# A change to a kernel

A Trainium2 kernel in Tile for eight cores. Each change is traced through the code before it is run; then its result is given, and at the end why.

## The inputs

From the reference program:

~~~python
kernel_name = 'mk_prb_d2_jaxref_r4_4f7185'
~~~

The reference program's inputs, by name, type and shape, before any split over the cores:

~~~text
L0_attn_x: bfloat16 [16, 512, 256]
L0_attn_Wq: bfloat16 [1024, 256]
L0_attn_Wk: bfloat16 [1024, 256]
L0_attn_Wv: bfloat16 [1024, 256]
L0_attn_Wa: bfloat16 [1024, 256]
L0_attn_ba: bfloat16 [1024]
L0_attn_Wb: bfloat16 [16, 256]
L0_attn_bb: bfloat16 [16]
L0_attn_Wg: bfloat16 [1024, 256]
L0_attn_Wo: bfloat16 [256, 1024]
L0_attn_qcw: bfloat16 [1024, 1, 4]
L0_attn_qcb: bfloat16 [1024]
L0_attn_kcw: bfloat16 [1024, 1, 4]
L0_attn_kcb: bfloat16 [1024]
L0_attn_vcw: bfloat16 [1024, 1, 4]
L0_attn_vcb: bfloat16 [1024]
L0_attn_ln_w: bfloat16 [64]
L0_attn_ln_b: bfloat16 [64]
L0_ffn_W_base: bfloat16 [256, 256]
L0_ffn_b_base: bfloat16 [256]
L0_ffn_gate_W: bfloat16 [10, 256]
L0_ffn_gate_b: bfloat16 [10]
L0_ffn_lora_down: bfloat16 [10, 4, 256]
L0_ffn_lora_up: bfloat16 [10, 256, 4]
L1_attn_w_qkv: bfloat16 [256, 768]
L1_attn_b_qkv: bfloat16 [768]
L1_attn_w_out: bfloat16 [256, 256]
L1_attn_b_out: bfloat16 [256]
L1_ffn_kernel: bfloat16 [256, 256]
L1_ffn_bias: bfloat16 [256]
L1_ffn_a: bfloat16 [256, 16]
L1_ffn_b: bfloat16 [16, 256]
~~~

## The kernel

This version passes the check below. Parts that the changes do not touch are left out, as marked.

~~~python
import math
from contextlib import ExitStack
import ml_dtypes
import numpy as np
import concourse.bass as bass
import concourse.tile as tile
from concourse import mybir
from concourse.kernels.custom_comms.mesh import tile_mesh_allgather_device
BF = mybir.dt.bfloat16
F32 = mybir.dt.float32
ALU = mybir.AluOpType
ACT = mybir.ActivationFunctionType
AX = mybir.AxisListType
def input_shard_spec():
    return {"L0_attn_x": (("core_a", "core_b", "hbm"), None, None)}
def _constants():
# ... lines 17 to 35 left out
    c["ones"] = np.ones((128, 128))
    tt = np.arange(32)
    c["mask"] = np.concatenate([t[:, None] < tt[None, :], t[:, None] <= tt[None, :]], 1).astype(np.float32)
# ... lines 39 to 47 left out
    c["one16"] = (p % 32 == 16).astype(np.float32)[:, None]
    blk = np.zeros((128, 128), np.float32)
    for q in range(4):
        blk[32 * q:32 * q + 16, 32 * q + 16] = 1.0
    c["blk"] = blk
    off, cols, n = {}, [], 0
    for k, v in c.items():
        off[k] = (n, v.shape[1])
# ... lines 56 to 61 stand in the diff
    with ExitStack() as es:
        ctx = es.enter_context
        const = ctx(tc.tile_pool(name="const", bufs=1))
        keep = ctx(tc.tile_pool(name="keep", bufs=1))
        mm = nc.tensor.matmul
        tt = nc.vector.tensor_tensor
        tcopy = nc.vector.tensor_copy
        wpool = ctx(tc.tile_pool(name="wT", bufs=1))
        lnp = ctx(tc.tile_pool(name="lnp", bufs=3))
        act = tc.alloc_tile_pool(name="act", bufs=1)
        wtmp = tc.alloc_tile_pool(name="wtmp", bufs=1)
        psj = tc.alloc_tile_pool(name="psj", bufs=6, space=bass.MemoryType.PSUM)
        pss_ = tc.alloc_tile_pool(name="pss", bufs=2, space=bass.MemoryType.PSUM)
        def job_ps():
            return psj.tile([128, 512], F32, tag="j", name="j")
        def sm(dtype=F32, n=512):
            return pss_.tile([128, n], dtype, tag="s", name="s")
        arr, off = _constants()
        ctab = nc.inline_tensor(arr, name="ctab")
        cst = const.tile([128, arr.shape[1]], BF, name="cst")
        def C(k):
            o, n = off[k]
            return cst[:, o:o + n]
        ident = C("ident")
# ... lines 86 to 93 left out
        def natural(nm, q):
            nat = wtmp.tile([128, 8, 256], BF, name="nat", tag="nat", bufs=3)
# ... lines 96 to 110 left out
        cw = const.tile([128, 3, 8, 4], BF, name="cw")
        cb_bf = const.tile([128, 3, 8], BF, name="cb_bf")
        for i, nm in ((1, "k"), (2, "v"), (0, "q")):
# ... lines 114 to 117 left out
        cb = const.tile([128, 3, 8], F32, name="cb")
# ... lines 119 to 123 left out
        def transposed(nm, pool):
            dst = wT[nm] = pool.tile([128, 2, 1024], BF, name=f"{nm}T")
# ... lines 126 to 142 left out
        mv = lnp.tile([128, 8, 2], F32, name="mv", bufs=1)
# ... lines 144 to 146 left out
        for X in range(8):
            st = lnp.tile([128, 6], F32, tag="lnst", name="lnst")
# ... lines 149 to 160 left out
        for X in range(8):
            xf = lnp.tile([128, 256], F32, tag="xf", name="xf")
            nc.vector.tensor_scalar(xf[:], xb[:, X, :], mv[:, X, 0:1], rsx[:, X:X + 1], ALU.subtract, ALU.mult)
            xn = lnp.tile([128, 256], BF, tag="xn", name="xn")
# ... lines 165 to 174 left out
        def xl(X, k):
            return xnT[:, k, 2 * X:2 * X + 2].rearrange("p s c -> p (s c)")
        KQ = act.tile([128, 8, 16, 2, 2, 32], BF, name="KQ")
        VT = act.tile([128, 8, 16, 2, 32], BF, name="VT")
# ... lines 179 to 194 left out
        def conv(z, i, hp):
            dst = VT[:, hp] if i == 2 else KQ[:, hp, :, 1 if i == 0 else 0]
# ... lines 197 to 202 left out
        def load_small():
# ... lines 204 to 207 left out
            small = g["small"] = const.tile([66, 256], BF, name="small")
# ... lines 209 to 231 left out
            g["upT"] = wpool.tile([41, 256], BF, name="upT")
            q.dma_start(out=g["upT"][40:41, :], in_=ins["L0_ffn_b_base"].rearrange("(o e) -> o e", o=1))
            return g
        def small_weights(g):
            wbT = g["wbT"] = wpool.tile([128, 2, 256], BF, name="wbT")
            smT = g["smT"] = wpool.tile([128, 2, 66], BF, name="smT")
# ... lines 238 to 241 left out
                nc.tensor.transpose(ps[:, 512 + k * 128:512 + k * 128 + 66], g["small"][:, k * 128:(k + 1) * 128], ident[0:66, 0:66])
# ... lines 243 to 247 left out
            nc.vector.tensor_scalar(g["upT"][0:40, :], ps[0:40, 0:256], 0.25, None, ALU.mult)
        def small_proj(g):
# ... lines 250 to 255 left out
            smT = g["smT"]
            for half in range(2):
                ps = sm()
                for q in range(4):
                    X = half * 4 + q
# ... lines 261 to 281 left out
        def experts():
            lg = hlog[:, :, 40:50]
            m8 = wtmp.tile([128, 8, 8], F32, name="m8")
# ... lines 285 to 288 left out
            w12 = wtmp.tile([128, 8, 2], F32, name="w12")
# ... lines 290 to 292 left out
            e1 = wtmp.tile([128, 8, 10], F32, name="e1")
            tt(e1[:], lg, m8[:, :, 0:1].to_broadcast([128, 8, 10]), ALU.is_ge)
            e2 = wtmp.tile([128, 8, 10], F32, name="e2")
# ... lines 296 to 300 left out
            hw = wtmp.tile([128, 8, 10, 4], BF, name="hw")
# ... lines 302 to 308 left out
        def load_wo():
            natO = wtmp.tile([128, 2, 1024], BF, name="nat", tag="nat", bufs=3)
            for n in range(2):
                for u in range(2):
                    nc.sync.dma_start(out=natO[:, n].rearrange("p (h q u i) -> p u h q i", h=4, q=2, u=2)[:, u],
                                      in_=ins["L0_attn_Wo"].rearrange("(n p) (h u q i) -> n u p h q i", p=128, h=4, u=2, q=2)[n, u])
            return natO
        wo_w = wpool.tile([128, 8, 256], BF, name="wo_w")
        def prep_wo(natO):
            for half in range(2):
                ps = sm(BF, 1024)
                for q in range(4):
                    for n in range(2):
                        nc.tensor.transpose(ps[:, (q * 2 + n) * 128:(q * 2 + n + 1) * 128],
                                            natO[:, n, (half * 4 + q) * 128:(half * 4 + q + 1) * 128], ident)
                o4 = slice(half * 4, half * 4 + 4)
                nc.scalar.mul(wo_w[:, o4, :].rearrange("p a b -> p (a b)"), ps[:], 0.5)
        wq_n = keep.tile([128, 2, 768], BF, name="wq_n")
        wqk = keep.tile([128, 2, 2, 16, 32], BF, name="wqk")
        bq_row = keep.tile([1, 768], BF, name="bq_row")
        bqk = keep.tile([128, 2, 4], F32, name="bqk")
        VA = keep.tile([128, 8, 16, 32], BF, name="VA")
        wo_n = keep.tile([128, 4, 256], BF, name="wo_n")
# ... lines 332 to 337 stand in the diff
            q.dma_start(out=bq_row[:], in_=ins["L1_attn_b_qkv"].rearrange("(o e) -> o e", o=1))
            nc.gpsimd.memset(wo_n[:], 0.0)
            for h in range(4):
                q.dma_start(out=wo_n[32 * h:32 * h + 16], in_=ins["L1_attn_w_out"].rearrange("(g h d) c -> h d g c", h=4, d=16)[h])
            q.dma_start(out=fb[0:1, :], in_=ins["L1_attn_b_out"].rearrange("(o e) -> o e", o=1))
            q.dma_start(out=fb[1:2, :], in_=ins["L1_ffn_bias"].rearrange("(o e) -> o e", o=1))
            l1g["kn"] = wtmp.tile([128, 2, 256], BF, name="kn")
            q.dma_start(out=l1g["kn"][:], in_=ins["L1_ffn_kernel"].rearrange("(k p) c -> p k c", p=128))
            l1g["an"] = wtmp.tile([128, 2, 16], BF, name="an")
            q.dma_start(out=l1g["an"][:], in_=ins["L1_ffn_a"].rearrange("(k p) c -> p k c", p=128))
            l1g["bn"] = wtmp.tile([16, 256], BF, name="bn")
            q.dma_start(out=l1g["bn"][:], in_=ins["L1_ffn_b"][:, :])
            nc.gpsimd.memset(wqk[:], 0.0)
            for k in range(2):
                for c in range(2):
                    nc.gpsimd.tensor_copy(wqk[:, k, c, :, 0:16], wq_n[:, k, c * 256:(c + 1) * 256].rearrange("p (h d) -> p h d", d=16))
            bqt = wtmp.tile([128, 2, 4], BF, name="bqt")
            nc.gpsimd.memset(bqt[:], 0.0)
            for h in range(4):
                q.dma_start(out=bqt[32 * h:32 * h + 16], in_=ins["L1_attn_b_qkv"].rearrange("(c g h d) -> h d c g", c=3, g=4, h=4)[h, :, 0:2])
# ... lines 358 to 361 left out
        def quantize():
# ... lines 363 to 378 left out
            kq = wtmp.tile([128, 512], F32, name="kq")
# ... lines 380 to 386 left out
            aT = wtmp.tile([16, 256], BF, name="aT")
# ... lines 388 to 419 left out
        for j, (i, nm, hp) in enumerate(jobs):
# ... lines 421 to 429 left out
        ba_row, lnf, wbT, upT = g["ba"], g["lnf"], g["wbT"], g["upT"]
# ... lines 431 to 437 left out
        psp = tc.alloc_tile_pool(name="psp", bufs=4, space=bass.MemoryType.PSUM)
        pso_ = tc.alloc_tile_pool(name="pso", bufs=2, space=bass.MemoryType.PSUM)
        x1 = keep.tile([128, 8, 256], F32, name="x1")
        xn1c = keep.tile([128, 2, 16, 64], BF, name="xn1c")
        lp = tc.alloc_tile_pool(name="loop", bufs=2)
        eba = lp.tile([128, 512], F32, name="eba", bufs=1)
        ps = pso_.tile([128, 512], F32, tag="po", name="po_")
# ... lines 445 to 450 left out
        def po_(dtype=F32, n=512):
# ... lines 452 to 454 left out
        P = [dict() for _ in range(17)]
# ... lines 456 to 459 left out
        def prep_a(c):
            d = P[c]
            def f0():
                ps = d["t_a"] = pp()
                for k in range(2):
                    for par in range(2):
                        r = slice(par * 64, par * 64 + 64)
                        mm(ps[r, :], lhsT=xnT[:, k, c], rhs=wT["Wa"][:, k, par * 512:(par + 1) * 512], start=k == 0, stop=k == 1, skip_group_check=True)
            def f1():
                e = d["e"] = lp.tile([128, 512], F32, tag="e", name="e")
                nc.scalar.activation(e[:], d["t_a"][:], ACT.Exp, scale=-1.0)
                (nc.gpsimd if c > 2 else nc.vector).tensor_tensor(e[:], e[:], eba[:], ALU.mult)
            def f2():
                e = d["e"]
                sp = d["sp"] = lp.tile([128, 512], BF, tag="sp", name="sp", bufs=5)
                nc.scalar.activation(sp[:], e[:], ACT.Ln, bias=1.0)
                PE = d["PE"] = lp.tile([128, 512], BF, tag="PE", name="PE", bufs=4)
                bb = bta[:, c].unsqueeze(2).to_broadcast([128, 8, 64])
                nc.gpsimd.tensor_tensor(v8(e[:]), v8(e[:]), bb, ALU.mult)
                nc.gpsimd.tensor_tensor(v8(PE[:]), v8(e[:]), bb, ALU.add)
            return [f0, f1, f2]
        def prep_al(c):
            d = P[c - 1]
            def f0():
                pal = d["t_al"] = [pp(), pp()]
                for j, s in enumerate((P[c - 1]["sp"], P[c]["sp"])):
                    for par, b in quads:
                        r, q = rows(par, b)
                        mm(pal[b][par * 64:par * 64 + 64, :], lhsT=C("mhalf")[r, :], rhs=s[r, :], start=j == 0, stop=j == 1,
                           tile_position=(q, par * 64), skip_group_check=True)
            def f1():
                al = d["al"] = lp.tile([128, 2, 512], BF, tag="al", name="al", bufs=3)
                for b in range(2):
                    nc.scalar.activation(al[:, b], d["t_al"][b][:], ACT.Exp)
            return [f0, f1]
        def token_major(dst, src, rhs):
            for hp in range(8):
                for par, b in quads:
                    r, q = rows(par, b)
                    pr = slice(par * 64, par * 64 + 64)
                    mm(dst[r, hp * 64:(hp + 1) * 64], lhsT=src(pr, hp, b), rhs=rhs(pr, hp, b), start=hp == 0, stop=hp == 7,
                       tile_position=(par * 64, q), skip_group_check=True)
        def prep_k(c):
            d = P[c]
            def f0():
                d["t_k"] = pp()
                token_major(d["t_k"], lambda pr, hp, b: KQ[pr, hp, c, 0, b, :], lambda pr, hp, b: ident[pr, pr])
            def f1():
                Kt = d["Kt"] = lp.tile([128, 512], BF, tag="Kt", name="Kt", bufs=4)
                nc.scalar.copy(Kt[:], d["t_k"][:])
            return [f0, f1]
        def prep_g(c):
            d = P[c]
            def f0():
                d["t_g"] = pp()
                token_major(d["t_g"], lambda pr, hp, b: KQ[pr, hp, c, 0, b, :], lambda pr, hp, b: KQ[pr, hp, c, :, b, :])
            def f1():
                G = d["G"] = lp.tile([128, 8, 2, 32], BF, tag="G", name="G", bufs=4)
                tt(G[:].rearrange("p h c t -> p h (c t)"), v8(d["t_g"][:]), maskv, ALU.mult)
            return [f0, f1]
        def prep_px(c):
            d = P[c]
            def f0():
                d["t_x"] = pp()
                mm(d["t_x"][:], lhsT=C("m_px"), rhs=d["sp"][:], start=True, stop=True)
            def f1():
                d["iP"] = lp.tile([128, 512], BF, tag="iP", name="iP")
                nc.scalar.activation(d["iP"][:], d["t_x"][:], ACT.Exp, scale=-1.0)
            return [f0, f1]
        def prep_v(c):
            d = P[c]
            def f0():
                d["t_v"] = pp()
                token_major(d["t_v"], lambda pr, hp, b: VT[pr, hp, c, b, :], lambda pr, hp, b: ident[pr, pr])
            def f1():
                w0 = d["w0"] = lp.tile([128, 512], BF, tag="w0", name="w0", bufs=3)
                nc.vector.scalar_tensor_tensor(w0[:], d["t_v"][:], -64.0, d["iP"][:], ALU.mult, ALU.mult)
            return [f0, f1]
        def prep_po(c):
            d = P[c]
            def f0():
                d["t_o"] = pp()
                mm(d["t_o"][:], lhsT=C("m_po"), rhs=d["sp"][:], start=True, stop=True)
            def f1():
                Po = d["Po"] = lp.tile([128, 512], BF, tag="Po", name="Po", bufs=4)
                nc.scalar.activation(Po[:], d["t_o"][:], ACT.Exp)
# ... lines 546 to 548 left out
        def inter(z, c, kq, R, first, last):
            for b in range(2):
                for hp in range(8):
                    for par in range(2):
                        r, q = rows(par, b)
                        pr = slice(par * 64, par * 64 + 64)
                        mm(z[r, hp * 64:(hp + 1) * 64], lhsT=KQ[pr, hp, c, kq, b, :], rhs=R[pr, b, hp * 64:(hp + 1) * 64],
                           start=first and hp == 0, stop=last and hp == 7, tile_position=(par * 64, q), skip_group_check=True)
        def intra(z, G, kq, U, first, last):
            for hp in range(8):
                for par, b in quads:
                    r, q = rows(par, b)
                    mm(z[r, hp * 64:(hp + 1) * 64], lhsT=G[r, hp, kq, :], rhs=U[r, hp * 64:(hp + 1) * 64],
                       start=first and hp == 0, stop=last and hp == 7, tile_position=(q, q), skip_group_check=True)
        def scale(c, z):
            U = lp.tile([128, 512], BF, tag="U", name="U", bufs=4)
            nc.vector.scalar_tensor_tensor(U[:], z[:], -1.0, P[c]["PE"][:], ALU.mult, ALU.mult)
            return U
        def s_base(c):
            z = P[c]["z"] = zt()
            mm(z[:], lhsT=ident, rhs=P[c]["w0"][:], start=True, stop=False, skip_group_check=True)
        def s_first(c, R):
            d = P[c]
            if R is not None:
                inter(d["z"], c, 0, R, False, False)
            d["dU"] = d["U"] = scale(c, d["z"])
        def s_iter(c, it):
            d = P[c]
# ... lines 577 to 582 stand in the diff
        def s_r0(c, R):
            d = P[c]
            d["Rp"] = [pp(), pp()]
            if R is not None:
                for b in range(2):
                    mm(d["Rp"][b][:], lhsT=ident, rhs=R[:, b, :], start=True, stop=False, skip_group_check=True)
        def s_r1(c, R):
            d = P[c]
            for hp in range(8):
                for par, b in quads:
                    r, q = rows(par, b)
                    mm(d["Rp"][b][par * 64:par * 64 + 64, hp * 64:(hp + 1) * 64], lhsT=d["Kt"][r, hp * 64:(hp + 1) * 64],
                       rhs=d["U"][r, hp * 64:(hp + 1) * 64], start=R is None and hp == 0, stop=hp == 7,
                       tile_position=(q, par * 64), skip_group_check=True)
            Rn = d["R"] = lp.tile([128, 2, 512], BF, tag="Rn", name="Rn")
            for b in range(2):
                tt(Rn[:, b], d["Rp"][b][:], d["al"][:, b], ALU.mult)
        def s_o0(c, R):
            z = P[c]["zo"] = zt()
            if R is not None:
                inter(z, c, 1, R, True, False)
        def s_o1(c, R):
            d = P[c]
            def f0():
                intra(d["zo"], d["G"], 1, d["U"], R is None, True)
            def f1():
                o_t = d["o"] = lp.tile([128, 512], BF, tag="o", name="o")
                tt(o_t[:], d["zo"][:], d["Po"][:], ALU.mult)
            def f2():
                po = d["t_ot"] = psp.tile([128, 1024], BF, tag="pp", name="pp")
                for n in range(4):
                    nc.tensor.transpose(po[:, n * 128:(n + 1) * 128], d["o"][:, n * 128:(n + 1) * 128], ident)
            def f3():
                if c % 2 == 0:
                    d["oT"] = lp.tile([128, 8, 2, 64], BF, tag="oT", name="oT")
                else:
                    d["oT"] = P[c - 1]["oT"]
                nc.scalar.copy(d["oT"][:, :, c % 2, :], d["t_ot"][:, 0:512].rearrange("p (n c) -> p n c", n=8))
            return [f0, f1, f2, f3]
        def post(X):
# ... lines 623 to 638 left out
            def var():
# ... lines 640 to 642 left out
            def rstd():
                ve = lp.tile([16, 128], F32, tag="ve", name="ve")
                nc.scalar.activation(ve[:], t["v"][0:16, 0:128], ACT.Ln, bias=epsc[0:16, 0:1])
                t["r"] = lp.tile([16, 128], BF, tag="rsd", name="rsd")
                nc.scalar.activation(t["r"][:], ve[:], ACT.Exp, scale=-0.5)
# ... lines 648 to 676 left out
            def resid():
                tt(x1[:, X, :], t["y"][:, 0:256], xb[:, X, :], ALU.add)
                st = lnp.tile([128, 6], F32, tag="lnst", name="lnst")
                nc.vector.bn_stats(st[:], x1[:, X, :])
                t["mv"] = lnp.tile([128, 2], F32, tag="mv1", name="mv1")
                nc.vector.bn_aggr(t["mv"][:], st[:])
            def rstd1():
                l1v = lnp.tile([128, 1], F32, tag="l1v", name="l1v")
                nc.scalar.activation(l1v[:], t["mv"][:, 1:2], ACT.Ln, bias=epsc[:, 2:3])
                t["l1r"] = lnp.tile([128, 1], F32, tag="l1r", name="l1r")
                nc.scalar.activation(t["l1r"][:], l1v[:], ACT.Exp, scale=-0.5)
            def xnorm():
                t["xn"] = lnp.tile([128, 256], BF, tag="xn", name="xn")
                nc.vector.tensor_scalar(t["xn"][:], x1[:, X, :], t["mv"][:, 0:1], t["l1r"][:], ALU.subtract, ALU.mult)
            def xtr():
                t["xt"] = psp.tile([128, 1024], BF, tag="pp", name="pp")
                for k in range(2):
                    nc.tensor.transpose(t["xt"][:, k * 128:(k + 1) * 128], t["xn"][:, k * 128:(k + 1) * 128], ident)
            def xev():
                nc.vector.tensor_copy(xn1c[:, :, 2 * X:2 * X + 2].rearrange("p k s c -> p k (s c)"),
                                      t["xt"][:, 0:256].rearrange("p (k c) -> p k c", k=2))
            def seq(*fs):
                def f():
                    for g in fs:
                        g()
                return f
            def none():
# ... lines 704 to 709 stand in the diff
                pend.setdefault(slot + k, []).append(f)
        def now(*pieces):
            for st in zip(*pieces):
                for f in st:
                    f()
        v0 = prep_v(0)
        now(prep_k(0), prep_g(0))
# ... lines 717 to 725 left out
        now(prep_v(1))
        now(prep_a(2))
        now(prep_al(2))
        R = None
        with tc.manual_schedule(engines={mybir.EngineType.PE, mybir.EngineType.Activation, mybir.EngineType.DVE}):
            s_base(0)
            for c in range(16):
                t0 = 4 * c
                n = c + 2 < 16
                def run(slot, *new):
                    for f in pend.pop(slot, []):
                        f()
                    for p in new:
                        p[0]()
                        add(slot + 1, p[1:])
                s_first(c, R)
# ... lines 742 to 746 left out
                run(t0, *new)
                s_iter(c, 0)
                new = []
                if c + 3 < 16:
                    new.append(prep_a(c + 3))
                if n:
                    new += [prep_k(c + 2), prep_px(c + 2)]
                run(t0 + 1, [lambda: s_o0(c, R)], *new)
                s_iter(c, 1)
# ... lines 756 to 762 stand in the diff
            for slot in range(64, 64 + 30):
                for f in pend.pop(slot, []):
                    f()
            assert not pend
        lp.release()
        act.release()
# ... lines 769 to 779 stand in the diff
            return pq.tile([128, 512], F32, tag="q", name="q512")
        x1b = l1.tile([128, 2, 4, 256], F32, name="x1b")
        xn1b = l1.tile([128, 2, 2, 512], BF, name="xn1b")
        for b in range(2):
            for xo in range(2):
                for s in range(2):
                    o = xo * 64 + s * 32
                    (nc.sync if s else nc.gpsimd).dma_start(out=x1b[o:o + 32, b], in_=x1[s * 64 + b * 32:s * 64 + b * 32 + 32].rearrange("p (k o) d -> p k o d", o=2)[:, :, xo])
            for k in range(2):
                nc.gpsimd.tensor_copy(xn1b[:, k, b].rearrange("p (c t) -> p c t", c=16), xn1c[:, k, :, b * 32:b * 32 + 32])
        OT = l1.tile([128, 4, 2, 512], BF, name="OT")
# ... lines 791 to 796 stand in the diff
                r = slice(32 * j, 32 * j + 32)
                for k in range(2):
                    mm(ps[r, 0:256], lhsT=xn1c[:, k, kt * 4 + j, b * 32:b * 32 + 32], rhs=wq_n[:, k, 512:768], start=k == 0, stop=False,
                       tile_position=(0, 32 * j), skip_group_check=True)
            mm(ps[:, 0:256], lhsT=ones_row, rhs=bq_row[:, 512:768], start=False, stop=True, skip_group_check=True)
            tcopy(VA[:, b * 4 + kt, :, 0:16], ps[:, 0:256].rearrange("p (h d) -> p h d", d=16))
        qst = {}
        def queries_q(b, g):
            ps = q512()
            for k in range(2):
                mm(ps[:], lhsT=wqk[:, k, 0, g * 4:g * 4 + 4, :].rearrange("p h d -> p (h d)"),
                   rhs=xn1c[:, k, :, b * 32:b * 32 + 32], start=k == 0, stop=k == 1)
            qT = l1w.tile([128, 512], BF, tag="qT", name="qT", bufs=3)
            nc.vector.tensor_scalar(qT[:], ps[:], bqk[:, 0, g:g + 1], 0.25, ALU.add, ALU.mult)
            absq = l1w.tile([128, 512], BF, tag="absq", name="absq", bufs=3)
            nc.vector.scalar_tensor_tensor(absq[:], qT[:], -1.0, qT[:], ALU.mult, ALU.max)
# ... lines 813 to 829 left out
        pieces = [(0, 0, 512), (1, 0, 256), (1, 256, 128), (1, 384, 128)]
        steps = [(pc, g, kp, hh) for pc in pieces for g in range(4) for kp in range(pc[2] // 128) for hh in range(2)]
        sc_, ex_, acc = {}, {}, {}
        def score(u):
            (b, q0, qn), g, kp, hh = steps[u]
            n = 512 // qn
            pss = sc_[u] = psc.tile([128, 2, n, qn], F32, tag="sc", name="sc")
            for j in range(n):
                kt = kp * n + j
# ... lines 839 to 847 left out
        def weigh(u):
            pc, g, kp, hh = steps[u]
            b, q0, qn = pc
            n = 512 // qn
            if kp == 0 and hh == 0:
                acc["po"] = pav.tile([128, 512], F32, tag="po", name="po")
            po = acc["po"]
            for j in range(n):
                kt = kp * n + j
                for h2 in range(2):
                    h = hh * 2 + h2
                    mm(po[32 * h:32 * h + 32, 0:qn], lhsT=VA[:, b * 4 + kt, g * 4 + h, :], rhs=ex_[u][:, h2, j], start=kt == 0, stop=kt == 3,
                       tile_position=(0, 32 * h), skip_group_check=True)
            if kp == 4 // n - 1 and hh == 1:
                tcopy(OT[:, g, b, q0:q0 + qn], po[:, 0:qn])
        def sums(pc):
            b, q0, qn = pc
            pr = q512(pc == pieces[3])
            for g in range(4):
                mm(pr[:, 0:qn], lhsT=C("gs")[:, g * 128:(g + 1) * 128], rhs=OT[:, g, b, q0:q0 + qn], start=g == 0, stop=g == 3)
# ... lines 868 to 873 stand in the diff
                pb = q512(pc == pieces[3])
                mm(pb[:, 0:qn], lhsT=C("bc")[:, g * 128:(g + 1) * 128], rhs=acc[pc, "rc"][:, 0:qn], start=True, stop=True)
                o = OT[:, g, b, q0:q0 + qn]
                tt(o, o, pb[:, 0:qn], ALU.mult)
        def finish_a(b, kt):
            py = acc["y", b, kt] = q512()
            tk = slice(kt * 128, (kt + 1) * 128)
            for k in range(2):
                mm(py[:, 0:256], lhsT=xn1b[:, k, b, tk], rhs=weff[:, k, :], start=k == 0, stop=False)
            mm(py[:, 0:256], lhsT=C("ones")[0:2, :], rhs=fb[:], start=False, stop=False)
        def finish_b(b, kt):
            py = acc["y", b, kt]
# ... lines 886 to 905 stand in the diff
        def query_at(b, g, q, k, f):
            at(q, queries_q, b, g)
            at(k, queries_k, b, g)
            at(f, queries_b, b, g)
        at(1, queries_k, 0, 1)
        at(2, values, 0, 2)
        at(3, values, 0, 3)
        at(5, queries_b, 0, 1)
        query_at(0, 2, 6, 7, 11)
        query_at(0, 3, 9, 12, 16)
        for kt, v in enumerate((8, 13, 15, 17)):
            at(v, values, 1, kt)
        query_at(1, 0, 10, 14, 18)
# ... lines 919 to 924 stand in the diff
        for kt in range(4):
            at(44 + kt, finish, 0, kt)
        at(47, send, pieces[0])
        at(49, sums, pieces[1])
        for g in range(4):
            at(52 + g, normalize, pieces[1], [g])
        at(56, finish, 1, 0)
        at(57, finish, 1, 1)
        at(57, send, pieces[1])
        at(58, sums, pieces[2])
        for g in range(4):
            at(60 + g // 2, normalize, pieces[2], [g])
        at(62, finish, 1, 2)
        at(62, send, pieces[2])
        at(63, finish_a, 1, 3)
# ... lines 940 to 944 left out
        with tc.manual_schedule(engines={mybir.EngineType.PE, mybir.EngineType.Activation}):
            score(0)
            score(1)
            for kt in range(2):
                values(0, kt)
# ... lines 950 to 956 left out
                    f()
                if v + 1 < nv:
                    score(2 * v + 2)
                    score(2 * v + 3)
                for f in side.get(2 * v + 1, []):
                    f()
            weigh(2 * nv - 2)
# ... lines 964 to 968 stand in the diff
~~~

## The check

Each version is built for the chip and then run in the instruction-level simulator with its race detector on. The run must end, and the outputs must be finite and agree with the reference within bounds. A version can fail by a data race, a semaphore race, a deadlock, NaN or inf, wrong values, a read of memory that it has not written, or a refusal by the build. The simulator fills memory that was never written with NaN and refuses most reads of bytes that still belong to an earlier tile. Tile gives a tile its slot at its first write; tiles of one tag take their slots in the order in which the code first writes them, while other ready work may be reordered; a deadlock over slots is found when the kernel is built.

## Change 1, to the kernel above

~~~diff
--- before.py
+++ after.py
@@ -56,6 +56,315 @@
         n += v.shape[1]
         cols.append(v)
     return np.concatenate(cols, 1).astype(ml_dtypes.bfloat16), off
+def _exact(tc, ins, out, cst, off, upT, wq_n, weff, fb):
+    nc = tc.nc
+    mm = nc.tensor.matmul
+    tt = nc.vector.tensor_tensor
+    tcopy = nc.vector.tensor_copy
+    xk = nc.dram_tensor("xk", [512, 32, 129], F32)
+    xva = nc.dram_tensor("xva", [512, 4, 32, 32], F32)
+    xo = nc.dram_tensor("xo", [512, 4, 32, 16], F32)
+    xz = [nc.dram_tensor(f"xz{i}", [2, 515, 1024], F32) for i in range(3)]
+    def C(k):
+        o, n = off[k]
+        return cst[:, o:o + n]
+    with ExitStack() as es:
+        fx = es.enter_context(tc.tile_pool(name="fx", bufs=1))
+        fp = es.enter_context(tc.tile_pool(name="fp", bufs=4, space=bass.MemoryType.PSUM))
+        def ps():
+            return fp.tile([128, 512], F32, tag="p", name="fps")
+        cur = [fx]
+        def tl(shape, nm, dtype=F32):
+            return cur[0].tile(shape, dtype, tag=nm, name=nm)
+        idf = tl([128, 128], "idf")
+        tcopy(idf[:], C("ident"))
+        eps = tl([128, 1], "eps")
+        nc.vector.memset(eps[:], 1e-5)
+        ones = C("ones")
+        def transpose(dst, src):
+            p = ps()
+            n, m = src.shape[0], src.shape[1]
+            nc.tensor.transpose(p[0:m, 0:n], src, idf[0:n, 0:n])
+            tcopy(dst, p[0:m, 0:n])
+        def bcast(vec, n, nm):
+            row = tl([1, 4096], "brow", BF)
+            nc.sync.dma_start(out=row[:, 0:n], in_=vec)
+            dst = tl([128, n], nm)
+            for o in range(0, n, 512):
+                w = min(512, n - o)
+                p = ps()
+                mm(p[:, 0:w], lhsT=ones[0:1, :], rhs=row[:, o:o + w], start=True, stop=True)
+                tcopy(dst[:, o:o + w], p[:, 0:w])
+            return dst
+        def weights(w, n, nm):
+            dst = tl([128, 2, n * 128], nm)
+            for j in range(n):
+                nat = tl([128, 256], "wnat", BF)
+                nc.sync.dma_start(out=nat[:], in_=w[j * 128:(j + 1) * 128, :])
+                natf = tl([128, 256], "wnatf")
+                tcopy(natf[:], nat[:])
+                for k in range(2):
+                    transpose(dst[:, k, j * 128:(j + 1) * 128], natf[:, k * 128:(k + 1) * 128])
+            return dst
+        def rstd(dst, var, scale=1.0):
+            nc.scalar.activation(dst, var, ACT.Ln, bias=eps[:], scale=scale)
+            nc.scalar.activation(dst, dst, ACT.Exp, scale=-0.5)
+        def layernorm(src, dst, dT, m):
+            st = tl([128, 6], "st")
+            nc.vector.bn_stats(st[:], src)
+            mv = tl([128, 2], "mv")
+            nc.vector.bn_aggr(mv[:], st[:])
+            r = tl([128, 1], "rs")
+            rstd(r[:], mv[:, 1:2])
+            nc.vector.tensor_scalar(dst, src, mv[:, 0:1], r[:], ALU.subtract, ALU.mult)
+            for k in range(2):
+                transpose(dT[:, k, m, :], dst[:, k * 128:(k + 1) * 128])
+        def sigmoid(dst, src):
+            nc.scalar.activation(dst, src, ACT.Tanh, scale=0.5)
+            nc.vector.tensor_scalar(dst, dst, 0.5, 0.5, ALU.mult, ALU.add)
+        xt = tl([128, 8, 256], "xt")
+        xT = tl([128, 2, 8, 128], "xT")
+        xn = tl([128, 256], "xn")
+        for m in range(8):
+            b, q = m // 4, m % 4
+            xl = tl([128, 256], "xl", BF)
+            nc.sync.dma_start(out=xl[:], in_=ins["L0_attn_x"][b, q * 128:(q + 1) * 128, :])
+            tcopy(xt[:, m], xl[:])
+            layernorm(xt[:, m], xn[:], xT, m)
+        def project(wt, m, dst):
+            for h in range(2):
+                p = ps()
+                for k in range(2):
+                    mm(p[:], lhsT=xT[:, k, m, :], rhs=wt[:, k, h * 512:(h + 1) * 512], start=k == 0, stop=k == 1)
+                tcopy(dst[:, h * 512:(h + 1) * 512], p[:])
+        hl = tl([128, 8, 66], "hl")
+        x1 = tl([128, 8, 256], "x1f")
+        x1T = tl([128, 2, 8, 128], "x1T")
+        first = ExitStack()
+        cur[0] = first.enter_context(tc.tile_pool(name="f1", bufs=1))
+        zero = tl([3, 1024], "zero")
+        nc.vector.memset(zero[:], 0.0)
+        z = tl([128, 1024], "z")
+        acc = tl([128, 1024], "acc")
+        tmp = tl([128, 1024], "tmp")
+        def put_va(src, m, o):
+            b, q = m // 4, m % 4
+            v = src.rearrange("p (h q i) -> p q h i", q=4, i=16)
+            for iq in range(4):
+                nc.sync.dma_start(out=xva[q * 128:(q + 1) * 128, iq, b * 16:(b + 1) * 16, o:o + 16], in_=v[:, iq])
+        for i, nm in enumerate("kqv"):
+            wt = weights(ins[f"L0_attn_W{nm}"], 8, "wt")
+            for b in range(2):
+                nc.sync.dma_start(out=xz[i][b, 0:3, :], in_=zero[:])
+            for m in range(8):
+                project(wt, m, z)
+                nc.sync.dma_start(out=xz[i][m // 4, 3 + (m % 4) * 128:131 + (m % 4) * 128, :], in_=z[:])
+            cwb = bcast(ins[f"L0_attn_{nm}cw"].rearrange("(o c) u r -> o (c u r)", o=1), 4096, "cwb")
+            cwv = cwb[:].rearrange("p (c r) -> p c r", r=4)
+            cbb = bcast(ins[f"L0_attn_{nm}cb"].rearrange("(o c) -> o c", o=1), 1024, "cbb")
+            for m in range(8):
+                b, q = m // 4, m % 4
+                for r in range(4):
+                    nc.sync.dma_start(out=z[:], in_=xz[i][b, q * 128 + r:q * 128 + r + 128, :])
+                    if r:
+                        tt(tmp[:], z[:], cwv[:, :, r], ALU.mult)
+                        tt(acc[:], acc[:], tmp[:], ALU.add)
+                    else:
+                        tt(acc[:], z[:], cwv[:, :, r], ALU.mult)
+                tt(acc[:], acc[:], cbb[:], ALU.add)
+                nc.scalar.activation(tmp[:], acc[:], ACT.Silu)
+                if nm == "v":
+                    put_va(tmp[:], m, 0)
+                else:
+                    if nm == "k":
+                        nc.vector.tensor_scalar(tmp[:], tmp[:], 0.125, None, ALU.mult)
+                    nc.sync.dma_start(out=xk[q * 128:(q + 1) * 128, b * 16:(b + 1) * 16, i * 64:(i + 1) * 64],
+                                      in_=tmp[:].rearrange("p (h j) -> p h j", j=64))
+        wt = weights(ins["L0_attn_Wa"], 8, "wt")
+        bab = bcast(ins["L0_attn_ba"].rearrange("(o c) -> o c", o=1), 1024, "cbb")
+        for m in range(8):
+            project(wt, m, z)
+            tt(z[:], z[:], bab[:], ALU.add)
+            sigmoid(tmp[:], z[:])
+            put_va(tmp[:], m, 16)
+        small = tl([66, 256], "small", BF)
+        nc.sync.dma_start(out=small[0:16], in_=ins["L0_attn_Wb"][:, :])
+        nc.sync.dma_start(out=small[16:56], in_=ins["L0_ffn_lora_down"].rearrange("e r d -> (e r) d"))
+        nc.sync.dma_start(out=small[56:66], in_=ins["L0_ffn_gate_W"][:, :])
+        smallf = tl([66, 256], "smallf")
+        tcopy(smallf[:], small[:])
+        smT = tl([128, 2, 66], "smT")
+        for k in range(2):
+            transpose(smT[:, k], smallf[:, k * 128:(k + 1) * 128])
+        bbb = bcast(ins["L0_attn_bb"].rearrange("(o c) -> o c", o=1), 16, "bbb")
+        gbb = bcast(ins["L0_ffn_gate_b"].rearrange("(o c) -> o c", o=1), 10, "gbb")
+        for m in range(8):
+            p = ps()
+            for k in range(2):
+                mm(p[:, 0:66], lhsT=xT[:, k, m, :], rhs=smT[:, k, :], start=k == 0, stop=k == 1)
+            tcopy(hl[:, m], p[:, 0:66])
+            tt(hl[:, m, 0:16], hl[:, m, 0:16], bbb[:], ALU.add)
+            tt(hl[:, m, 56:66], hl[:, m, 56:66], gbb[:], ALU.add)
+            sigmoid(hl[:, m, 0:16], hl[:, m, 0:16])
+            b, q = m // 4, m % 4
+            nc.sync.dma_start(out=xk[q * 128:(q + 1) * 128, b * 16:(b + 1) * 16, 128:129], in_=hl[:, m, 0:16].unsqueeze(2))
+        S = tl([128, 16, 64], "S")
+        nc.vector.memset(S[:], 0.0)
+        kq = tl([128, 129], "kq")
+        va = tl([128, 32], "va")
+        w = tl([128, 16, 64], "w")
+        er = tl([128, 16], "er")
+        ot = tl([128, 16], "ot")
+        with tc.For_i(0, 512, 1) as t:
+            for iq in range(4):
+                nc.sync.dma_start(out=kq[iq * 32:(iq + 1) * 32, :], in_=xk[bass.ds(t, 1), :, :].rearrange("o c e -> (o c) e"))
+            nc.scalar.dma_start(out=va[:], in_=xva[bass.ds(t, 1), :, :, :].rearrange("o q c e -> (o q c) e"))
+            kb = kq[:, 0:64].unsqueeze(1).to_broadcast([128, 16, 64])
+            qb = kq[:, 64:128].unsqueeze(1).to_broadcast([128, 16, 64])
+            tt(w[:], S[:], kb, ALU.mult)
+            nc.vector.tensor_reduce(er[:], w[:], axis=AX.X, op=ALU.add)
+            tt(er[:], er[:], va[:, 0:16], ALU.subtract)
+            nc.vector.tensor_scalar(er[:], er[:], kq[:, 128:129], None, ALU.mult)
+            tt(S[:], S[:], va[:, 16:32].unsqueeze(2).to_broadcast([128, 16, 64]), ALU.mult)
+            tt(w[:], kb, er[:].unsqueeze(2).to_broadcast([128, 16, 64]), ALU.mult)
+            tt(S[:], S[:], w[:], ALU.subtract)
+            tt(w[:], S[:], qb, ALU.mult)
+            nc.vector.tensor_reduce(ot[:], w[:], axis=AX.X, op=ALU.add)
+            nc.sync.dma_start(out=xo[bass.ds(t, 1), :, :, :].rearrange("o q c e -> (o q c) e"), in_=ot[:])
+        wg = weights(ins["L0_attn_Wg"], 8, "wt")
+        wb = weights(ins["L0_ffn_W_base"], 2, "wb")
+        woT = tl([128, 8, 256], "woT")
+        for r in range(2):
+            no = tl([128, 1024], "no", BF)
+            nc.sync.dma_start(out=no[:], in_=ins["L0_attn_Wo"][r * 128:(r + 1) * 128, :])
+            tcopy(z[:], no[:])
+            for n in range(8):
+                transpose(woT[:, n, r * 128:(r + 1) * 128], z[:, n * 128:(n + 1) * 128])
+        lw = bcast(ins["L0_attn_ln_w"].rearrange("(o c) -> o c", o=1), 64, "lw")
+        lb = bcast(ins["L0_attn_ln_b"].rearrange("(o c) -> o c", o=1), 64, "lb")
+        upf = tl([41, 256], "upf")
+        tcopy(upf[:], upT[:])
+        hT = tl([64, 128], "hT")
+        nc.vector.memset(hT[:], 1.0)
+        ogT = tl([128, 8, 128], "ogT")
+        mu = tl([128, 16], "mu")
+        for m in range(8):
+            b, q = m // 4, m % 4
+            for iq in range(4):
+                nc.sync.dma_start(out=z[:].rearrange("p (h q i) -> p q h i", q=4, i=16)[:, iq],
+                                  in_=xo[q * 128:(q + 1) * 128, iq, b * 16:(b + 1) * 16, :])
+            o3 = z[:].rearrange("p (h i) -> p h i", i=64)
+            t3 = tmp[:].rearrange("p (h i) -> p h i", i=64)
+            mb = mu[:].unsqueeze(2).to_broadcast([128, 16, 64])
+            nc.vector.tensor_reduce(mu[:], o3, axis=AX.X, op=ALU.add)
+            nc.vector.tensor_scalar(mu[:], mu[:], 1.0 / 64, None, ALU.mult)
+            tt(o3, o3, mb, ALU.subtract)
+            tt(t3, o3, o3, ALU.mult)
+            nc.vector.tensor_reduce(mu[:], t3, axis=AX.X, op=ALU.add)
+            rstd(mu[:], mu[:], 1.0 / 64)
+            tt(o3, o3, mb, ALU.mult)
+            tt(o3, o3, lw[:].unsqueeze(1).to_broadcast([128, 16, 64]), ALU.mult)
+            tt(o3, o3, lb[:].unsqueeze(1).to_broadcast([128, 16, 64]), ALU.add)
+            project(wg, m, acc)
+            sigmoid(acc[:], acc[:])
+            tt(z[:], z[:], acc[:], ALU.mult)
+            for n in range(8):
+                transpose(ogT[:, n], z[:, n * 128:(n + 1) * 128])
+            lg = hl[:, m, 56:66]
+            m8 = tl([128, 8], "m8f")
+            nc.vector.max(m8[:], lg)
+            w12 = tl([128, 2], "w12f")
+            tt(w12[:, 0:1], m8[:, 0:1], m8[:, 1:2], ALU.subtract)
+            nc.vector.tensor_scalar(w12[:, 1:2], w12[:, 0:1], -1.0, None, ALU.mult)
+            sigmoid(w12[:], w12[:])
+            e1 = tl([128, 10], "e1f")
+            e2 = tl([128, 10], "e2f")
+            nc.vector.tensor_scalar(e1[:], lg, m8[:, 0:1], None, ALU.is_ge)
+            nc.vector.tensor_scalar(e2[:], lg, m8[:, 1:2], None, ALU.is_ge)
+            tt(e2[:], e2[:], e1[:], ALU.subtract)
+            nc.vector.tensor_scalar(e1[:], e1[:], w12[:, 0:1], None, ALU.mult)
+            nc.vector.tensor_scalar(e2[:], e2[:], w12[:, 1:2], None, ALU.mult)
+            tt(e1[:], e1[:], e2[:], ALU.add)
+            hw = tl([128, 10, 4], "hwf")
+            tt(hw[:], hl[:, m, 16:56].rearrange("p (e r) -> p e r", r=4), e1[:].unsqueeze(2).to_broadcast([128, 10, 4]), ALU.mult)
+            transpose(hT[0:40], hw[:].rearrange("p e r -> p (e r)"))
+            p = ps()
+            for n in range(8):
+                mm(p[:, 0:256], lhsT=ogT[:, n], rhs=woT[:, n], start=n == 0, stop=False)
+            for k in range(2):
+                mm(p[:, 0:256], lhsT=xT[:, k, m, :], rhs=wb[:, k, :], start=False, stop=False)
+            mm(p[:, 0:256], lhsT=hT[0:41], rhs=upf[:], start=False, stop=True)
+            tt(x1[:, m], xt[:, m], p[:, 0:256], ALU.add)
+            layernorm(x1[:, m], xn[:], x1T, m)
+        first.close()
+        cur[0] = es.enter_context(tc.tile_pool(name="f2", bufs=1))
+        wq = tl([128, 2, 768], "wqf")
+        tcopy(wq[:], wq_n[:])
+        we = tl([128, 2, 256], "wef")
+        tcopy(we[:], weff[:])
+        won = tl([128, 2, 256], "won", BF)
+        nc.sync.dma_start(out=won[:], in_=ins["L1_attn_w_out"].rearrange("(k p) c -> p k c", p=128))
+        wo = tl([128, 2, 256], "wof")
+        tcopy(wo[:], won[:])
+        vb = bcast(ins["L1_attn_b_qkv"].rearrange("(o c) -> o c", o=1)[:, 512:768], 256, "vb")
+        qkb = tl([16, 2, 16], "qkb", BF)
+        for c in range(2):
+            nc.sync.dma_start(out=qkb[:, c], in_=ins["L1_attn_b_qkv"].rearrange("(c h d) -> c d h", c=3, d=16)[c])
+        qkf = tl([16, 2, 16], "qkf")
+        tcopy(qkf[:], qkb[:])
+        mine = tl([128, 8, 256], "fmine", BF)
+        V = tl([128, 4, 256], "V")
+        qk = tl([16, 2, 512], "qk")
+        pr = tl([128, 512], "pr")
+        pT = tl([128, 4, 128], "pT")
+        at = tl([128, 4, 256], "at")
+        aT = tl([128, 2, 128], "aTf")
+        nm = tl([128, 1], "nm")
+        rs = tl([128, 1], "rsum")
+        for b in range(2):
+            for kt in range(4):
+                p = ps()
+                for k in range(2):
+                    mm(p[:, 0:256], lhsT=x1T[:, k, b * 4 + kt, :], rhs=wq[:, k, 512:768], start=k == 0, stop=k == 1)
+                tt(V[:, kt], p[:, 0:256], vb[:], ALU.add)
+            for h in range(16):
+                for c in range(2):
+                    p = ps()
+                    for k in range(2):
+                        mm(p[0:16, :], lhsT=wq[:, k, c * 256 + h * 16:c * 256 + h * 16 + 16],
+                           rhs=x1T[:, k, b * 4:b * 4 + 4, :].rearrange("p m t -> p (m t)"), start=k == 0, stop=k == 1)
+                    nc.vector.tensor_scalar(qk[:, c], p[0:16, :], qkf[:, c, h:h + 1], None, ALU.add)
+                for qt in range(4):
+                    p = ps()
+                    mm(p[:], lhsT=qk[:, 0, qt * 128:(qt + 1) * 128], rhs=qk[:, 1], start=True, stop=True)
+                    nc.vector.reduce_max(nm[:], p[:], axis=AX.X)
+                    nc.vector.tensor_scalar(nm[:], nm[:], -0.25, None, ALU.mult)
+                    nc.scalar.activation(pr[:], p[:], ACT.Exp, bias=nm[:], scale=0.25)
+                    nc.vector.tensor_reduce(rs[:], pr[:], axis=AX.X, op=ALU.add)
+                    nc.vector.reciprocal(rs[:], rs[:])
+                    for kt in range(4):
+                        transpose(pT[:, kt], pr[:, kt * 128:(kt + 1) * 128])
+                    p = ps()
+                    for kt in range(4):
+                        mm(p[:, 0:16], lhsT=pT[:, kt], rhs=V[:, kt, h * 16:h * 16 + 16], start=kt == 0, stop=kt == 3)
+                    nc.vector.tensor_scalar(at[:, qt, h * 16:h * 16 + 16], p[:, 0:16], rs[:], None, ALU.mult)
+            for qt in range(4):
+                m = b * 4 + qt
+                for k in range(2):
+                    transpose(aT[:, k], at[:, qt, k * 128:(k + 1) * 128])
+                p = ps()
+                for k in range(2):
+                    mm(p[:, 0:256], lhsT=aT[:, k], rhs=wo[:, k], start=k == 0, stop=False)
+                for k in range(2):
+                    mm(p[:, 0:256], lhsT=x1T[:, k, m, :], rhs=we[:, k], start=False, stop=False)
+                mm(p[:, 0:256], lhsT=ones[0:2, :], rhs=fb[:], start=False, stop=True)
+                tt(mine[:, m], p[:, 0:256], x1[:, m], ALU.add)
+        every = tl([128, 8, 2048], "fevery", BF)
+        tile_mesh_allgather_device(tc, every[:], mine[:].rearrange("p m d -> p (m d)"), "R p f -> S p R f",
+                                   replica_groups=[list(range(8))])
+        o = out.rearrange("(r b) (k p) d -> b k p r d", b=2, p=128)
+        for m in range(8):
+            nc.sync.dma_start(out=o[m // 4, m % 4], in_=every[:, :, m * 256:(m + 1) * 256])
 def kernel(tc, ins, outs):
     nc = tc.nc
     out = outs[0]
@@ -332,6 +641,11 @@
         fb = keep.tile([2, 256], BF, name="fb")
         weff = keep.tile([128, 2, 256], BF, name="weff")
         l1g = {}
+        csq = keep.tile([128, 2, 16], F32, name="csq")
+        pmin = keep.tile([128, 512], BF, name="pmin")
+        nc.gpsimd.memset(pmin[:], 1.0)
+        fl = keep.tile([128, 8], F32, name="fl")
+        nc.gpsimd.memset(fl[:], 1.0)
         def load_l1():
             q = nc.gpsimd
             q.dma_start(out=wq_n[:], in_=ins["L1_attn_w_qkv"].rearrange("(k p) c -> p k c", p=128))
@@ -577,6 +891,7 @@
             intra(d["z"], d["G"], 0, d["dU"], False, it == 1)
             Un = scale(c, d["z"])
             if it == 0:
+                d["U1"] = Un
                 d["dU"] = lp.tile([128, 512], BF, tag="dU", name="dU")
                 tt(d["dU"][:], Un[:], d["U"][:], ALU.subtract)
             d["U"] = Un
@@ -704,6 +1019,22 @@
                 pass
             return [cent(0), seq(sqr(0), cent(1)), sqr(1), var, rstd, seq(spread(0), spread(1)), norm(0), norm(1), gate, none,
                     seq(out0, out1(0)), out1(4), resid, rstd1, xnorm, xtr, xev]
+        def check(c):
+            d = P[c]
+            jk = {}
+            def f0():
+                tt(pmin[:], pmin[:], d["Po"][:], ALU.min)
+                for j, s in enumerate((d["U1"], d["U"])):
+                    jk[j] = lp.tile([128, 512], BF, tag=f"jk{j}", name="jk")
+                nc.gpsimd.tensor_tensor(jk[0][:], d["U"][:], d["U1"][:], ALU.subtract)
+                nc.gpsimd.tensor_tensor(jk[0][:], jk[0][:], d["Po"][:], ALU.mult)
+                nc.gpsimd.tensor_tensor(jk[1][:], d["U"][:], d["Po"][:], ALU.mult)
+            def f1():
+                pass
+            def f2():
+                for j in range(2):
+                    nc.scalar.activation(jk[j][:], jk[j][:], ACT.Square, accum_out=csq[:, j, c:c + 1])
+            return [f0, f1, f1, f2]
         pend = {}
         def add(slot, stages):
             for k, f in enumerate(stages):
@@ -756,7 +1087,7 @@
                 run(t0 + 2, *([prep_g(c + 2)] if n else []), *([[lambda: s_r0(c, R)]] if c < 15 else []))
                 if c < 15:
                     s_r1(c, R)
-                run(t0 + 3, s_o1(c, R), *([[lambda: s_base(c + 1)]] if c < 15 else []), *([prep_v(c + 2)] if n else []))
+                run(t0 + 3, s_o1(c, R), *([[lambda: s_base(c + 1)]] if c < 15 else []), *([prep_v(c + 2)] if n else []), check(c))
                 R = P[c].get("R")
                 if c % 2:
                     pend.setdefault(t0 + 7, []).append(lambda X=c // 2, s=t0 + 7: (lambda st: (st[0](), add(s + 1, st[1:])))(post(X)))
@@ -769,11 +1100,13 @@
         pso_.release()
         psp.release()
         psz.release()
-        psc = ctx(tc.tile_pool(name="psc", bufs=3, space=bass.MemoryType.PSUM))
-        pq = ctx(tc.tile_pool(name="pq", bufs=1, space=bass.MemoryType.PSUM))
-        pav = ctx(tc.tile_pool(name="pav", bufs=1, space=bass.MemoryType.PSUM))
-        l1 = ctx(tc.tile_pool(name="l1", bufs=1))
-        l1w = ctx(tc.tile_pool(name="l1w", bufs=2))
+        l1_pools = ExitStack()
+        ctx2 = l1_pools.enter_context
+        psc = ctx2(tc.tile_pool(name="psc", bufs=3, space=bass.MemoryType.PSUM))
+        pq = ctx2(tc.tile_pool(name="pq", bufs=1, space=bass.MemoryType.PSUM))
+        pav = ctx2(tc.tile_pool(name="pav", bufs=1, space=bass.MemoryType.PSUM))
+        l1 = ctx2(tc.tile_pool(name="l1", bufs=1))
+        l1w = ctx2(tc.tile_pool(name="l1w", bufs=2))
         def q512(tail=False):
             if tail:
                 return psc.tile([128, 2, 512], F32, tag="sc", name="sc")[:, 0]
@@ -791,6 +1124,8 @@
         QA = l1.tile([128, 2, 4, 512], BF, name="QA")
         KA = l1.tile([128, 2, 4, 512], BF, name="KA")
         mine = l1.tile([128, 2, 4, 256], BF, name="mine")
+        last = l1.tile([128, 272], BF, name="last")
+        nc.gpsimd.memset(last[:, 256:272], 1.0)
         def values(b, kt):
             ps = q512()
             for j in range(4):
@@ -868,6 +1203,21 @@
             rc = acc[pc, "rc"] = l1w.tile([128, 512], BF, tag="rc", name="rc")
             with nc.allow_low_precision("softmax weights are bf16"):
                 nc.vector.reciprocal(rc[:, 0:qn], pr[:, 0:qn])
+            i = pieces.index(pc)
+            ok = [l1w.tile([128, qn], BF, tag=f"ok{j}", name="ok") for j in range(2)]
+            nc.gpsimd.tensor_scalar(ok[0][:], rc[:, 0:qn], 1e30, None, ALU.is_le)
+            nc.gpsimd.tensor_scalar(ok[1][:], rc[:, 0:qn], 1e-30, None, ALU.is_ge)
+            nc.gpsimd.tensor_tensor(ok[0][:], ok[0][:], ok[1][:], ALU.mult)
+            acc[i, "ok"] = ok[0]
+        def range_flag(i):
+            nc.vector.tensor_reduce(fl[:, i:i + 1], acc[i, "ok"][:], axis=AX.X, op=ALU.min)
+        def fixed_point_flags():
+            cs = l1w.tile([128, 16], F32, tag="cs", name="cs")
+            nc.vector.tensor_scalar(cs[:], csq[:, 1], 2.0 ** -12, 1e30, ALU.mult, ALU.min)
+            tt(cs[:], csq[:, 0], cs[:], ALU.is_le)
+            nc.vector.tensor_reduce(fl[:, 4:5], cs[:], axis=AX.X, op=ALU.min)
+            nc.vector.tensor_reduce(fl[:, 5:6], pmin[:], axis=AX.X, op=ALU.min)
+            nc.vector.tensor_scalar(fl[:, 5:6], fl[:, 5:6], 1e-35, None, ALU.is_ge)
         def normalize(pc, gs):
             b, q0, qn = pc
             for g in gs:
@@ -886,20 +1236,23 @@
             tk = slice(kt * 128, (kt + 1) * 128)
             for g in range(4):
                 mm(py[:, 0:256], lhsT=OT[:, g, b, tk], rhs=wo_n[:, g, :], start=False, stop=g == 3)
-            tt(mine[:, b, kt], py[:, 0:256], x1b[:, b, kt], ALU.add)
+            tt(last[:, 0:256] if (b, kt) == (1, 3) else mine[:, b, kt], py[:, 0:256], x1b[:, b, kt], ALU.add)
         def finish(b, kt):
             finish_a(b, kt)
             finish_b(b, kt)
         def send(pc):
             b, q0, qn = pc
             n = qn // 128
-            every = l1.tile([128, 8, n * 256], BF, name=f"every{b}_{q0}")
-            tile_mesh_allgather_device(tc, every[:], mine[:, b, q0 // 128:q0 // 128 + n].rearrange("p k d -> p (k d)"),
-                                       "R p f -> S p R f", replica_groups=[list(range(8))])
+            end = pc == pieces[3]
+            w = 272 if end else n * 256
+            every = l1.tile([128, 8, w], BF, name=f"every{b}_{q0}")
+            src = last[:] if end else mine[:, b, q0 // 128:q0 // 128 + n].rearrange("p k d -> p (k d)")
+            tile_mesh_allgather_device(tc, every[:], src, "R p f -> S p R f", replica_groups=[list(range(8))])
             o = out.rearrange("(r b) (k p) d -> b k p r d", b=2, p=128)[b]
             for k in range(n):
                 for h in range(2):
                     nc.sync.dma_start(out=o[q0 // 128 + k, :, h * 4:h * 4 + 4], in_=every[:, h * 4:h * 4 + 4, k * 256:(k + 1) * 256])
+            return every
         side = {}
         def at(u, f, *a):
             side.setdefault(u, []).append(lambda: f(*a))
@@ -919,6 +1272,10 @@
         query_at(1, 1, 19, 20, 24)
         query_at(1, 2, 21, 22, 26)
         query_at(1, 3, 23, 25, 29)
+        at(32, fixed_point_flags)
+        at(43, range_flag, 0)
+        at(55, range_flag, 1)
+        at(62, range_flag, 2)
         at(34, sums, pieces[0])
         for g in range(4):
             at(39 + g, normalize, pieces[0], [g])
@@ -964,5 +1321,19 @@
             weigh(2 * nv - 1)
             sums(pieces[3])
             normalize(pieces[3], range(4))
+            range_flag(3)
+            nc.vector.tensor_reduce(last[:, 256:257], fl[:], axis=AX.X, op=ALU.min)
             finish_b(1, 3)
-        send(pieces[3])
+        every = send(pieces[3])
+        bad = l1.tile([128, 2], F32, name="bad")
+        nc.vector.tensor_reduce(bad[:, 0:1], every[:, :, 256:257].rearrange("p r o -> p (r o)"), axis=AX.X, op=ALU.min)
+        badb = l1.tile([128, 1], BF, name="badb")
+        nc.vector.tensor_scalar(badb[:], bad[:, 0:1], 0.0, None, ALU.is_le)
+        pf = psc.tile([128, 2, 512], F32, tag="sc", name="sc")
+        mm(pf[0:1, 0, 0:1], lhsT=badb[:], rhs=C("ones")[:, 0:1], start=True, stop=True)
+        cnt = keep.tile([1, 1], mybir.dt.int32, name="cnt")
+        tcopy(cnt[:], pf[0:1, 0, 0:1])
+        l1_pools.close()
+        redo = nc.values_load(cnt[0:1, 0:1], min_val=0, max_val=128)
+        with tc.If(redo != 0):
+            _exact(tc, ins, out, cst, off, upT, wq_n, weff, fb)
~~~

### Trace

1. The hunks, in order.
 - `_exact`: new function with four kinds of DRAM scratch (`xk`, `xva`, `xo`, `xz`), pools `fx`, `f1`, `f2`, PSUM pool `fp` (4 banks), a `For_i` and an allgather.
 - `keep`: adds `csq` [128,2,16], `pmin` [128,512] and `fl` [128,8]; the last two are memset to 1.0.
 - `s_iter`: saves `d["U1"]`.
 - `check(c)`: tags `jk0` and `jk1` in `lp` (bufs 2), with DVE, Pool and ACT work.
 - `run(t0 + 3, ...)`: also takes `check(c)`.
 - The second-phase pools move into `l1_pools`.
 - `last` [128,272] replaces `mine[:, 1, 3]`.
 - `sums` gains `ok0` and `ok1`; `range_flag` and `fixed_point_flags` are new.
 - `send` has a 272-wide last piece and returns `every`.
 - The tail computes `cnt`, closes the pools, loads `redo`, and calls `_exact` under `tc.If`.

2. Stage timing of `check`. `run` calls `p[0]()` at t0+3 and `add(slot + 1, p[1:])` puts f1, f1, f2 at t0+4, t0+5 and t0+6. For c=0, f0 is at slot 3 and the Squares at 6; for c=7, 31 and 34; for c=15, 63 and 66. The drain covers slots 64 to 93, so `assert not pend` sees none of these left.

3. Is `d["Po"]` created by t0+3? The call that queues `prep_po` is in left-out lines. The existing `tt(o_t[:], d["zo"][:], d["Po"][:], ALU.mult)` is at t0+4, one slot later than the new read. `Po` has four buffers, which fits preparation well ahead, but the printed lines do not settle it.

4. Do the U slots survive the Pool reads? Each chunk writes three U tiles: `s_first`, it=0, it=1. With bufs=4, chunk c holds numbers 3c, 3c+1 and 3c+2. If the slots free in the order of their numbers, U1 = 3c+1 is overwritten by 3c+5, which is iteration 1 of chunk c+1, at about t0+5. Likewise U = 3c+2 is then overwritten by 3c+6, `s_first(c+2)`. Pool reads U1 in the first `jk[0]` subtract, issued at t0+3. The DVE write at t0+5, if it takes that slot, waits for that release, which depends only on U(c), already produced on DVE. That is a delay, with no cycle.

5. Do the `jk` slots form a cycle? jk(c+2) is first written at slot 4c+11 and needs the Square of chunk c, at 4c+6 on ACT. That Square needs only Pool products from 4c+3. Every edge points backward in program order, so manual ACT and DVE order plus Pool slot waits can be satisfied.

6. Legality in `check`: Pool touches only SBUF (U, U1, Po, jk). DVE's `pmin` minimum has both inputs in SBUF starting at partition 0, so one quadrant. The Square writes in place over the same bf16 elements, with `accum_out` a [128,1] fp32 column.

7. Who writes `csq` before `fixed_point_flags`? Columns `[:, j, c]` for j in 0..1 and c in 0..15 make 32 writes, all 32 columns. The read at side step 32 is in the second phase, ordered by Tile. `pmin` and `fl` start from memsets; `fl` columns 0..3 come from `range_flag`, 4 and 5 from `fixed_point_flags`, and 6 and 7 stay 1.0.

8. Flag order against `sums`: sums at 34, 49, 58 and the tail; `range_flag` at 43, 55, 62 and the tail. Each follows the `sums` that sets `acc[i, "ok"]`. The steps number 32+16+8+8 = 64, so every index up to 63 is visited. `ok0` has two buffers; piece 2 at 58 reuses piece 0's, read at 43. The tag's widths 512, 256 and 128 share the largest size.

9. The last piece. `finish_b(1,3)` writes `last[:, 0:256]`; the memset fills 256:272; the reduce overwrites column 256. All 272 columns are written before `send(pieces[3])`. `mine[:, 1, 3]` is now unwritten; is it sent? `pieces[2]` = (1,256,128) sends index 2 and `pieces[1]` sends 0 and 1, so no. The output store takes columns 0:256 of `every`, correct for k=0.

10. Is the bf16 output of `nc.vector.tensor_reduce(last[:, 256:257], ..., op=ALU.min)` refused? It lies outside `allow_low_precision`. A minimum of 0/1 values accumulates nothing. Whether the builder's check covers it is not printed; a residual risk.

11. Tail. `badb` is [128,1] bf16; the matmul has K=128, M=1, N=1 into `pf[0:1, 0, 0:1]`, within one bank, start and stop both set. `cnt` copies PSUM to int32 in `keep`, which outlives `l1_pools.close()`. The count is 0..128, inside `max_val=128`. `psc` is three two-bank buffers, and `pf` takes one freed slot.

12. Can cores disagree on the branch, with a collective inside? Every core reduces the gathered column 256 of all eight ranks, so `redo` is identical everywhere.

13. Which branch is taken? Flags require finite reciprocals in 1e-30..1e30, `Po` ≥ 1e-35, and a last refinement within 2^-12 in squared norm of the result. The starting kernel agrees with the reference on these inputs, so its two refinements presumably suffice. A false alarm would run a slower fp32 recomputation, not produce bad data in itself.

14. Space. Added to the loop phase: 4 KiB of `jk`, 1 KiB of `pmin`, 160 bytes of `csq` and `fl`; the full total cannot be formed from the printed lines. `_exact` runs after `lp`, `act` and the `l1` pools are gone: `fx` about 37 KiB, then `f1` about 80 KiB (`cwb` 16, `wt` 8, `woT` 8, `brow` 8, several of 4), then `f2` about 75 KiB with `fevery` 32 KiB. Against roughly 208 KiB usable, as the Trainium skill's SBUF page gives, that leaves some 90 KiB for the pools kept.

15. `_exact` operands for the build. The fp32 transposes use the fp32 `idf`; matmul pairs share a dtype (`ones` with `row` or `fb`, both bf16). Outputs are ≤512 fp32, one bank. `hT[0:41]` has 40 transposed rows plus the ones row, against `upf` [41,256]. `nc.vector.max` reads 10 elements. No instruction takes two PSUM tensors, and no Pool or DMA touches PSUM. `kq`, `va`, `w`, `er` and `ot` are first written inside `For_i` though made outside; f1 closes after the loop, so lifetimes nest.

16. The scratch `xk`, `xva` and `xo` is written and read back by DMA, and the Trainium skill says such pairs need a completion wait. Tile places the waits, and this matters only if the branch is taken.

17. Weighing. No certain fault was found on the normal path. The riskiest new access is Pool's late read of U1, closed by the slot release that the next U tile on its slot waits on (`tag="U"`, `bufs=4`). What remains is the build of the large conditional body and the unformed space total. The forecast is a pass with the branch not taken; a build refusal is the next likeliest result.

Verdict before the run: it passes the check (chance of passing: 69 in 100).

### Result

The version passed the check.

## Why change 1 passed

A near version read memory that it had not written, or went out of bounds:

~~~text
concourse.bass_interp.WorkerFailure: Worker process crashed during simulation: 1 (exit code 1), 2 (exit code 1), 3 (exit code 1), 4 (exit code 1), 6 (exit code 1), 7 (exit code 1), 8 (exit code 1)
Worker 1 raised RuntimeError: Attempt to read data for sbuf tensor last_7601 (id: 497) accessed memory that's potentially conflicting with
- VT_287 (line 487, id: 55)
(The other workers' errors are in this exception's `raised`, and on stderr.)
~~~

From that version to this one:

~~~diff
--- before.py
+++ after.py
@@ -1126,4 +1126,5 @@
         mine = l1.tile([128, 2, 4, 256], BF, name="mine")
         last = l1.tile([128, 272], BF, name="last")
+        nc.gpsimd.memset(last[:, 256:272], 1.0)
         def values(b, kt):
             ps = q512()
~~~

The fragile place is the widened last piece. `send(pieces[3])` now gathers all 272 columns of `last` through `src = last[:] if end else ...`, but the flag occupies one column only: `last[:, 256:257]`. The 256 result columns come from `finish_b(1, 3)`, column 256 from the final `nc.vector.tensor_reduce`, and columns 257 to 271 carry no data at all. Only `nc.gpsimd.memset(last[:, 256:272], 1.0)` writes those fifteen.

The near version differs by that line alone. Its message says a read of `last_7601` "accessed memory that's potentially conflicting with - VT_287": the fifteen unwritten columns still belonged to `VT`, a tile of pool `act`, released before `l1` was opened. The rule, from the check's description and this message, is that most reads of bytes still belonging to an earlier tile are refused. The message does not name the instruction, but the only reader of `last` in the code is the allgather's send of `last[:]`; the reduce and `finish_b` only write it.

With the memset, all 272 columns are written before the send, and Tile orders the later reduce of column 256 after the memset. The receivers use only `every[:, :, 256:257]` and columns 0 to 255, so the padding's value does not reach the output. The branch into `_exact` was not shown to be taken.

On a chip. No chip run of this version is shown, and a pass in the simulator leaves that open.

The trace in hindsight. Step 9 decided it: it counted 256 result columns, the memset's 256:272 and the reduce over column 256, and concluded that all 272 are written before `send(pieces[3])`, exactly what the near run shows to be needed. The weighing then named a different access, "Pool's late read of U1", as the riskiest; the near run broke on `last` instead.

One clause of step 4 is too strong: the release of U1 does not depend "only on U(c)", because the Pool subtract that reads U1 also writes `jk[0]`, and with two buffers that slot is freed only by the Square of chunk c-2 on ACT. That Square comes earlier in program order, as step 5 argues, so the conclusion that there is no cycle stands. No other false step was found.

The result settles the doubts of steps 10 and 14: the bf16 `min` reduce outside `allow_low_precision` was built, and the space sufficed. Step 3 rested on the left-out lines that queue `prep_po`; the pass answers it for this schedule. Step 13 guessed that the branch is not taken; the pass alone does not show which path ran.

To carry over. When a transfer is widened to carry a flag beside the data, count every column it sends and find the write of each, padding included, in a tile whose slot may lie over a released pool.
